# A change to a kernel

A Trainium2 kernel in raw Bass. Each change is traced through the code before it is run; then its result is given, and at the end why.

## The inputs

From the reference program:

~~~python
kernel_name = 'mk_cond_resid_d2_seqx_r2_6c9119'
~~~

The reference program's inputs, by name, type and shape:

~~~text
x: float32 [8, 1024, 512]
cond_1024: float32 [8, 512]
L0_cond_base_up: float32 [512, 512]
L0_cond_base_down: float32 [512, 512]
L0_cond_ln_gamma: float32 [512]
L0_cond_ln_beta: float32 [512]
L0_cond_W1: float32 [512, 512]
L0_cond_bias1: float32 [512]
L0_cond_W2: float32 [512, 16384]
L0_cond_bias2: float32 [16384]
L1_cond_Wx: float32 [512, 2048]
L1_cond_Wh: float32 [512, 2048]
L1_cond_b: float32 [2048]
~~~

## The kernel

This version passes the check below. Parts that the changes do not touch are left out, as marked.

~~~python
from contextlib import ExitStack
import concourse.bass as bass
from concourse import mybir
ALU = mybir.AluOpType
ACT = mybir.ActivationFunctionType
F32 = mybir.dt.float32
F16 = mybir.dt.float16
U32 = mybir.dt.uint32
AX_X = mybir.AxisListType.X
RMAX = bass.bass_isa.ReduceOp.max
P = 128
LN_EPS = 1e-5
H_SCALE = 2.0 ** 15
W_TOP = 2.0 ** 14
MAX_FLOOR = 2.0 ** -40
EXPONENT_BITS = 0x7F800000
def lowrank_mixer_then_lstm(nc, x, cond, base_up, base_down, ln_gamma, ln_beta, W1, bias1,
                            W2, bias2, Wx, Wh, b, out):
    NB, T, D = x.shape
    KC = D // P
    G = Wh.shape[1] // D
    R = W2.shape[1] // D // 4
    NG4 = G * D
    TB = 32
    NBLK = T // TB
    NCB = G * KC
    TOK = NB * TB
    TT = TOK // P
    BPT = NB // TT
    WCH = W2.shape[1] // 512
    DBL = 512 // R
    BR = NB * R
    assert (NB, KC, G, R, NCB, TT) == (8, 4, 4, 8, 16, 2) and D == 512
    adapt_dram = nc.dram_tensor("adapt_scratch", [WCH, NB, R, DBL], F32).ap()
    def lanes(w):
        return [w[P * q:P * (q + 1), :].rearrange("(B p) n -> p B n", p=32) for q in range(KC)]
    def in_lanes(ap):
        return ap.rearrange("a (q B p) -> a q B p", q=KC, B=KC)
    def lane_view(ap):
        return ap.rearrange("a (B q p) -> a q B p", q=KC, B=KC)
    with ExitStack() as ctx:
        def sb(name, shape, dt):
            return ctx.enter_context(nc.sbuf_tensor(name, shape, dt))
        def sem(name):
            return ctx.enter_context(nc.semaphore(name))
        banks = [ctx.enter_context(nc.psum_tensor(f"bank{i}", [P, 512], F32)) for i in range(8)]
        pace = {e: sem(f"pace_{e}") for e in ("sp", "pool", "dve")}
        ident = sb("ident", [P, P], F32)
        wh_hi = sb("wh_hi", [P, KC, NG4], F16)
        wh_lo = sb("wh_lo", [P, KC, NG4], F16)
        wx_l = sb("wx_l", [P, KC, NCB, P], F32)
        based = sb("based", [P, KC, D], F32)
        baseu = sb("baseu", [P, KC, D], F32)
        a2_c = sb("a2_c", [P, KC, BR], F32)
        b1_c = sb("b1_c", [P, KC, BR], F32)
        b2_t = sb("b2_t", [2 * BR, D], F32)
        a1_t = sb("a1_t", [2 * BR, D], F32)
        own = sb("own", [2 * BR, NB, TB], F32)
        bias_z = sb("bias_z", [P, NCB], F32)
        h0_z = sb("h0_z", [P, NCB, NB], F32)
        w_scale = sb("w_scale", [P, 1], F32)
        w_scale_h = sb("w_scale_h", [P, 1], F32)
        gate_scale = sb("gate_scale", [P, 1], F32)
        z_units = sb("z_units", [P, 1], F32)
        arena = sb("arena", [P, 24200], F32)
        at = [0]
        def take(parts, *dims):
            n = 1
            for d in dims:
                n *= d
            v = arena[0:parts, at[0]:at[0] + n]
            at[0] += n
            if len(dims) == 1:
                return v
            names = "abcd"[:len(dims)]
            return v.rearrange(f"z ({' '.join(names)}) -> z {' '.join(names)}", **dict(zip(names[1:], dims[1:])))
        wh32 = take(P, KC, NG4)
        wx32 = take(P, KC, NG4)
        bup = take(P, KC, D)
        w1_sb = take(P, KC, D)
        cond_sb = take(NB, D)
        cond_l = take(NB, D)
        gam = take(NB, D)
        bet = take(NB, D)
        cn = take(NB, D)
        cT = take(P, KC, NB)
        condT = take(P, KC, NB)
        b1_sb = take(P, KC)
        brow = take(NCB, P)
# ... lines 90 to 98 left out
        h0_t = take(P, 2, 8, 32)
        hidT = sb("hidT", [P, KC, NB], F32)
        ld_cond = sem("ld_cond")
        ld_small = sem("ld_small")
        ld_bias = sem("ld_bias")
        ld_w1 = sem("ld_w1")
        ld_wh = sem("ld_wh")
        ld_wx = sem("ld_wx")
        ld_bup = sem("ld_bup")
        ld_based = sem("ld_based")
        ident_zero = sem("ident_zero")
        ident_ok = sem("ident_ok")
        own_step = sem("own_step")
        ld_own = sem("ld_own")
        wx_ok = sem("wx_ok")
        ln_step = sem("ln_step")
        sdev_ok = sem("sdev_ok")
        cn_ok = sem("cn_ok")
        cT_ps = sem("cT_ps")
# ... lines 118 to 120 left out
        hid_ps = sem("hid_ps")
        hid_ok = sem("hid_ok")
        bup_ps = sem("bup_ps")
        bup_ok = sem("bup_ok")
        wmax_ok = sem("wmax_ok")
        wmax_all = sem("wmax_all")
        ws_step = sem("ws_step")
        whi_ok = sem("whi_ok")
        wlo_ok = sem("wlo_ok")
        bz_ok = sem("bz_ok")
        h0_zero = sem("h0_zero")
        h0_tr = sem("h0_tr")
        cond_l_ok = sem("cond_l_ok")
        h0_ps = sem("h0_ps")
        h0_ok = sem("h0_ok")
        with nc.Block() as block:
            @block.sync
            def _(sp):
                sp.dma_start(cond_sb, cond).then_inc(ld_cond, 16)
                sp.dma_start(gam, ln_gamma.partition_broadcast(NB)).then_inc(ld_small, 16)
                sp.dma_start(bet, ln_beta.partition_broadcast(NB)).then_inc(ld_small, 16)
                sp.dma_start(w1_sb, W1.rearrange("(c p) n -> p c n", p=P)).then_inc(ld_w1, 16)
                sp.dma_start(bup, base_up.rearrange("(c p) n -> p c n", p=P)).then_inc(ld_bup, 16)
                for q, rows in enumerate(lanes(Wh)):
                    sp.dma_start(wh32[32 * q:32 * q + 32], rows).then_inc(ld_wh, 16)
                for q, rows in enumerate(lanes(Wx)):
                    sp.dma_start(wx32[32 * q:32 * q + 32], rows).then_inc(ld_wx, 16)
                for q, rows in enumerate(lanes(base_down)):
                    sp.dma_start(based[32 * q:32 * q + 32], rows).then_inc(ld_based, 16)
                sp.wait_ge(ld_wx, 16 * KC)
                sp.wait_ge(ld_based, 16 * KC)
            @block.gpsimd
            def _(pool):
                nc.gpsimd.memset(ident[:], 0.0).then_inc(ident_zero, 1)
                pool.wait_ge(ident_zero, 1)
                nc.gpsimd.affine_select(out=ident[:], in_=ident[:], compare_op=ALU.not_equal, fill=1.0,
                                        base=0, pattern=[[-1, P]], channel_multiplier=1).then_inc(ident_ok, 1)
                nc.gpsimd.memset(own[0:BR], 1.0).then_inc(own_step, 1)
                pool.wait_ge(own_step, 1)
                nc.gpsimd.affine_select(out=own[0:BR], in_=own[0:BR], compare_op=ALU.is_ge, fill=0.0, base=0,
                                        pattern=[[-R, NB], [0, TB]], channel_multiplier=1).then_inc(own_step, 1)
                pool.wait_ge(own_step, 2)
                nc.gpsimd.affine_select(out=own[0:BR], in_=own[0:BR], compare_op=ALU.is_ge, fill=0.0, base=R - 1,
                                        pattern=[[R, NB], [0, TB]], channel_multiplier=-1).then_inc(own_step, 1)
                pool.wait_ge(own_step, 3)
                pool.dma_start(own[BR:2 * BR], own[0:BR]).then_inc(ld_own, 16)
                with nc.allow_non_contiguous_dma("512 bias values, once"):
                    pool.dma_start(b1_sb, bias1.rearrange("(c p) -> p c", p=P)).then_inc(ld_bias, 16)
                bv = b.rearrange("(g q h c p) -> h c g q p", g=G, q=KC, h=2, c=2)
                for h in range(2):
                    for c in range(2):
                        pool.dma_start(brow[8 * h + c:8 * h + c + 7:2, :].rearrange("g (q p) -> g q p", q=KC),
                                       bv[h, c]).then_inc(ld_bias, 16)
                pool.wait_ge(wmax_ok, 5)
                nc.gpsimd.partition_all_reduce(wexp, winv, P, RMAX).then_inc(wmax_all, 1)
                pool.wait_ge(ld_own, 16)
            @block.vector
            def _(dve):
                nc.vector.memset(banks[2][:], 0.0)
                nc.vector.memset(banks[3][:], 0.0).then_inc(h0_zero, 1)
                dve.wait_ge(ld_cond, 16)
                nc.vector.tensor_copy(lane_view(cond_l), in_lanes(cond_sb)).then_inc(cond_l_ok, 1)
                nc.vector.bn_stats(stats, cond_sb).then_inc(ln_step, 1)
                dve.wait_ge(ln_step, 1)
                nc.vector.bn_aggr(mv, stats).then_inc(ln_step, 1)
                dve.wait_ge(ln_step, 2)
                nc.vector.tensor_scalar(veps, mv[:, 1:2], LN_EPS, None, ALU.add).then_inc(ln_step, 1)
                dve.wait_ge(sdev_ok, 1)
                nc.vector.reciprocal(rstd, sdev).then_inc(ln_step, 1)
                dve.wait_ge(ln_step, 4)
                nc.vector.tensor_scalar(newt[:, 0:1], rstd, rstd, veps, ALU.mult, ALU.mult).then_inc(ln_step, 1)
                dve.wait_ge(ln_step, 5)
                nc.vector.tensor_scalar(newt[:, 1:2], newt[:, 0:1], -0.5, 1.5, ALU.mult, ALU.add).then_inc(ln_step, 1)
                dve.wait_ge(ln_step, 6)
                nc.vector.tensor_scalar(rstd, rstd, newt[:, 1:2], None, ALU.mult).then_inc(ln_step, 1)
                dve.wait_ge(ln_step, 7)
                nc.vector.tensor_scalar(cn, cond_sb, mv[:, 0:1], rstd, ALU.subtract, ALU.mult).then_inc(ln_step, 1)
                dve.wait_ge(ln_step, 8)
                dve.wait_ge(ld_small, 16 * 2)
                nc.vector.tensor_tensor(cn, cn, gam, ALU.mult).then_inc(ln_step, 1)
                dve.wait_ge(ln_step, 9)
                nc.vector.tensor_tensor(cn, cn, bet, ALU.add).then_inc(cn_ok, 1)
                dve.wait_ge(condT_ps, 1)
                nc.vector.tensor_copy(condT, banks[1][:, 0:KC * NB].rearrange("p (c n) -> p c n", c=KC)).then_inc(condT_ok, 1)
                dve.wait_ge(cT_ps, 1)
                nc.vector.tensor_copy(cT, banks[0][:, 0:KC * NB].rearrange("p (c n) -> p c n", c=KC)).then_inc(cT_ok, 1)
                for lc in range(KC):
                    dve.wait_ge(bup_ps, lc + 1)
                    nc.vector.tensor_scalar(lane_view(baseu[:, lc, :]), in_lanes(banks[4 + lc][:]), H_SCALE, None,
                                            ALU.mult).then_inc(bup_ok, 1)
                dve.wait_ge(ld_wh, 16 * KC)
                for kb in range(KC):
                    nc.vector.tensor_reduce(wmax[:, kb:kb + 1], wh32[:, kb, :], AX_X, ALU.max,
                                            apply_absolute_value=True).then_inc(wmax_ok, 1)
                dve.wait_ge(wmax_ok, 4)
                nc.vector.tensor_reduce(winv, wmax, AX_X, ALU.max).then_inc(wmax_ok, 1)
                dve.wait_ge(wmax_all, 1)
                nc.vector.tensor_scalar(wexp, wexp, MAX_FLOOR, None, ALU.max).then_inc(ws_step, 1)
                dve.wait_ge(ws_step, 1)
                nc.vector.tensor_scalar(wexp.bitcast(U32), wexp.bitcast(U32), EXPONENT_BITS, None,
# ... lines 221 to 223 left out
                dve.wait_ge(ws_step, 3)
                nc.vector.tensor_scalar(w_scale[:], winv, W_TOP, None, ALU.mult).then_inc(ws_step, 1)
                nc.vector.tensor_scalar(w_scale_h[:], winv, 0.5 * W_TOP, None, ALU.mult).then_inc(ws_step, 1)
                nc.vector.tensor_scalar(z_units[:], winv, W_TOP * H_SCALE, None, ALU.mult).then_inc(ws_step, 1)
                nc.vector.tensor_scalar(gate_scale[:], wexp, 1.0 / (W_TOP * H_SCALE), None, ALU.mult).then_inc(ws_step, 1)
                dve.wait_ge(ws_step, 7)
                for kb in range(KC):
                    for lo, hi, sc in ((0, 3 * D, w_scale_h), (3 * D, 4 * D, w_scale)):
                        nc.vector.tensor_scalar(wh_hi[:, kb, lo:hi], wh32[:, kb, lo:hi], sc[:, 0:1], None,
                                                ALU.mult).then_inc(whi_ok, 1)
                for kb in range(KC):
                    dve.wait_ge(whi_ok, 2 * kb + 2)
                    for lo, hi, sc in ((0, 3 * D, w_scale_h), (3 * D, 4 * D, w_scale)):
                        nc.vector.scalar_tensor_tensor(out=wh_lo[:, kb, lo:hi], in0=wh32[:, kb, lo:hi], scalar=sc[:, 0:1],
                                                       in1=wh_hi[:, kb, lo:hi], op0=ALU.mult,
                                                       op1=ALU.subtract).then_inc(wlo_ok, 1)
                nc.vector.tensor_scalar(bias_z[:], banks[1][:, 64:64 + NCB], z_units[:, 0:1], None,
                                        ALU.mult).then_inc(bz_ok, 1)
                dve.wait_ge(bz_ok, 1)
                for half in range(2):
                    nc.vector.tensor_scalar(bias_z[:, 8 * half:8 * half + 6], bias_z[:, 8 * half:8 * half + 6], 0.5, None,
                                            ALU.mult).then_inc(bz_ok, 1)
                dve.wait_ge(h0_ps, 1)
                for half in range(2):
                    nc.vector.transpose(h0_t[:, half].rearrange("p a b -> p (a b)"), banks[2 + half][:, 0:256]).then_inc(h0_tr, 1)
                dve.wait_ge(h0_tr, 2)
                for half in range(2):
                    nc.vector.tensor_scalar(h0_z[:, 8 * half:8 * half + 6, :], h0_t[:, half, 0:6, 0:NB], z_units[:, 0:1], 0.5,
                                            ALU.mult, ALU.mult).then_inc(h0_ok, 1)
                    nc.vector.tensor_scalar(h0_z[:, 8 * half + 6:8 * half + 8, :], h0_t[:, half, 6:8, 0:NB],
                                            z_units[:, 0:1], None, ALU.mult).then_inc(h0_ok, 1)
            @block.scalar
            def _(act):
                act.wait_ge(ln_step, 3)
                nc.scalar.activation(sdev, veps, ACT.Sqrt).then_inc(sdev_ok, 1)
                act.wait_ge(ld_bias, 16 * 5)
                for i in range(KC):
                    act.wait_ge(hid_ps, i + 1)
                    nc.scalar.activation(hidT[:, i, :], banks[0][:, 64 + i * NB:64 + (i + 1) * NB], ACT.Gelu,
                                         bias=b1_sb[:, i:i + 1]).then_inc(hid_ok, 1)
                act.wait_ge(ld_wx, 16 * KC)
                for kb in range(KC):
                    for g in range(G):
                        for half in range(2):
                            cb = 8 * half + 2 * g
                            src = wx32[:, kb, g * D:(g + 1) * D].rearrange("p (q h c l) -> p h c q l", q=KC, h=2, c=2)
                            nc.scalar.activation(wx_l[:, kb, cb:cb + 2, :].rearrange("p c (q l) -> p c q l", q=KC),
                                                 src[:, half], ACT.Copy, scale=0.5 if g < 3 else 1.0).then_inc(wx_ok, 1)
            @block.tensor
            def _(pe):
                pe.wait_ge(ident_ok, 1)
                pe.wait_ge(cond_l_ok, 1)
                for B in range(KC):
                    mm = nc.tensor.transpose(banks[1][:, B * NB:(B + 1) * NB], cond_l[:, B * P:(B + 1) * P], ident[0:NB, 0:NB])
                pe.wait_ge(ld_bias, 16 * 5)
                nc.tensor.transpose(banks[1][:, 64:64 + NCB], brow, ident[0:NCB, 0:NCB]).then_inc(condT_ps, 1)
                pe.wait_ge(ld_bup, 16)
                for lc in range(KC):
                    for kc in range(KC):
                        mm = nc.tensor.transpose(banks[4 + lc][:, kc * P:(kc + 1) * P], bup[:, kc, lc * P:(lc + 1) * P],
                                                 ident[:])
                    mm.then_inc(bup_ps, 1)
                pe.wait_ge(cn_ok, 1)
                for c in range(KC):
                    mm = nc.tensor.transpose(banks[0][:, c * NB:(c + 1) * NB], cn[:, c * P:(c + 1) * P], ident[0:NB, 0:NB])
                mm.then_inc(cT_ps, 1)
                pe.wait_ge(cT_ok, 1)
                pe.wait_ge(ld_w1, 16)
                for i in range(KC):
                    if i:
                        pe.wait_ge(hid_ok, i)
                    for c in range(KC):
                        mm = nc.tensor.matmul(banks[0][:, 64 + i * NB:64 + (i + 1) * NB], w1_sb[:, c, i * P:(i + 1) * P], cT[:, c, :],
                                              start=(c == 0), stop=(c == KC - 1))
                    mm.then_inc(hid_ps, 1)
                pe.wait_ge(condT_ok, 1)
                pe.wait_ge(ld_wh, 16 * KC)
                pe.wait_ge(h0_zero, 1)
                for half in range(2):
                    for kb in range(KC):
                        for q in range(KC):
                            mm = nc.tensor.matmul(
                                banks[2 + half][32 * q:32 * q + NB, 0:256], condT[:, kb, :],
                                wh32[:, kb, :].rearrange("p (g q c) -> p g q c", g=G, q=KC)[:, :, q, 64 * half:64 * half + 64],
                                start=(kb == 0), stop=(kb == KC - 1), tile_position=(0, 32 * q))
                mm.then_inc(h0_ps, 1)
        at[0] = 0
        NW = 4
        w2_sb = [take(P, KC, 512) for _ in range(NW)]
        b2_sb = [take(NB, 512) for _ in range(NW)]
        ad_sb = [take(NB, R, DBL) for _ in range(NW)]
        ld_w2 = [sem(f"ld_w2_{i}") for i in range(NW)]
        ad_ps = sem("ad_ps")
        ad_ok = sem("ad_ok")
        st_ad = [sem(f"st_ad_{i}") for i in range(NW)]
        w2_v = W2.rearrange("(c p) (w n) -> w p c n", p=P, n=512)
        bias2_v = bias2.rearrange("(w n) -> w n", n=512)
        with nc.Block() as block:
            @block.sync
            def _(sp):
                for i in range(NW):
                    sp.dma_start(w2_sb[i], w2_v[i]).then_inc(ld_w2[i], 16)
                    sp.dma_start(b2_sb[i], bias2_v[i].partition_broadcast(NB)).then_inc(ld_w2[i], 16)
                with sp.Fori(1, WCH // NW) as r:
                    for i in range(NW):
                        sp.wait_ge(ad_ok, (r - 1) * NW + (i + 1))
                        sp.sem_inc(pace["sp"], 1)
                        sp.dma_start(w2_sb[i], w2_v[bass.ds(r * NW + i, 1)].rearrange("a p c n -> p (a c) n")).then_inc(ld_w2[i], 16)
                        sp.dma_start(b2_sb[i], bias2_v[bass.ds(r * NW + i, 1), :].rearrange("a n -> (a n)").partition_broadcast(NB)
                                     ).then_inc(ld_w2[i], 16)
            @block.tensor
            def _(pe):
                def turn(r, first):
                    for i in range(NW):
                        pe.wait_ge(ld_w2[i], r * 32 + 32)
                        if i == 0 and not first:
                            pe.wait_ge(ad_ok, r * NW)
                        for c in range(KC):
                            mm = nc.tensor.matmul(banks[i][0:NB, :], hidT[:, c, :], w2_sb[i][:, c, :],
                                                  start=(c == 0), stop=(c == KC - 1))
                        mm.then_inc(ad_ps, 1)
                turn(0, True)
                with pe.Fori(1, WCH // NW) as r:
                    turn(r, False)
            @block.vector
            def _(dve):
                def turn(r, first):
                    for i in range(NW):
                        dve.wait_ge(ad_ps, r * NW + (i + 1))
                        if not first:
                            dve.wait_ge(st_ad[i], r * 16)
                        nc.vector.tensor_tensor(ad_sb[i].rearrange("b r d -> b d r"),
                                                banks[i][0:NB, :].rearrange("b (d r) -> b d r", r=R),
                                                b2_sb[i].rearrange("b (d r) -> b d r", r=R), ALU.add).then_inc(ad_ok, 1)
                turn(0, True)
                with dve.Fori(1, WCH // NW) as r:
                    turn(r, False)
            @block.scalar
            def _(act):
                with act.Fori(0, WCH // NW) as r:
                    for i in range(NW):
                        act.wait_ge(ad_ok, r * NW + (i + 1))
                        act.dma_start(adapt_dram[bass.ds(r * NW + i, 1)].rearrange("a b r d -> (a b) r d"),
                                      ad_sb[i]).then_inc(st_ad[i], 16)
                for i in range(NW):
                    act.wait_ge(st_ad[i], 16 * WCH // NW)
        at[0] = 0
        a2_t = take(BR, D)
        b1_t = take(BR, D)
        a1_raw = take(2 * BR, D)
        ld_nat = sem("ld_nat")
        ld_lane = sem("ld_lane")
        fac_ps = sem("fac_ps")
        fac_ok = sem("fac_ok")
        a1_ok = sem("a1_ok")
        with nc.Block() as block:
            @block.sync
            def _(sp):
                ad_v = adapt_dram.rearrange("(j q h) b r (c p) -> j h c (b r) q p", j=4, q=KC, c=2)
                for j, dst in ((1, b1_t), (3, b2_t[0:BR]), (3, b2_t[BR:2 * BR])):
                    sp.dma_start(dst.rearrange("r (w d) -> r w d", d=DBL),
                                 adapt_dram[8 * j:8 * j + 8].rearrange("w b r d -> (b r) w d")).then_inc(ld_nat, 16)
                for j, dst in ((2, a2_t), (0, a1_raw[0:BR]), (0, a1_raw[BR:2 * BR])):
                    for B in range(KC):
                        sp.dma_start(dst[:, B * P:(B + 1) * P].rearrange("r (q p) -> r q p", q=KC),
                                     ad_v[j, B // 2, B % 2]).then_inc(ld_lane, 16)
                sp.wait_ge(ld_nat, 16 * 3)
                sp.wait_ge(ld_lane, 16 * 3 * KC)
            @block.tensor
            def _(pe):
                pe.wait_ge(ld_nat, 16 * 3)
                pe.wait_ge(ld_lane, 16 * 3 * KC)
                for k in range(KC):
                    mm = nc.tensor.transpose(banks[0][:, k * BR:(k + 1) * BR], a2_t[:, k * P:(k + 1) * P], ident[0:BR, 0:BR])
                mm.then_inc(fac_ps, 1)
                for k in range(KC):
                    mm = nc.tensor.transpose(banks[1][:, k * BR:(k + 1) * BR], b1_t[:, k * P:(k + 1) * P], ident[0:BR, 0:BR])
                mm.then_inc(fac_ps, 1)
            @block.vector
            def _(dve):
                for i, dst in enumerate((a2_c, b1_c)):
                    dve.wait_ge(fac_ps, i + 1)
                    nc.vector.tensor_copy(dst[:], banks[i][:, 0:KC * BR].rearrange("p (k r) -> p k r", k=KC)).then_inc(fac_ok, 1)
                dve.wait_ge(ld_lane, 16 * 3 * KC)
                nc.vector.tensor_scalar(a1_t[:], a1_raw, H_SCALE, None, ALU.mult).then_inc(a1_ok, 1)
        at[0] = 0
        XS = 4
        xz = take(P, NCB, NB, 2 * TB)
        x2s = take(P, XS * KC, TOK)
        hs = take(P, KC, NB, 2 * TB)
        xn = take(P, TT, D)
        xl = take(P, TT, D)
        xT = take(P, KC, TOK)
        midT = take(P, KC, TOK)
# ... lines 418 to 432 left out
        def pair(name):
            return [sem(f"{name}0"), sem(f"{name}1")]
# ... lines 435 to 476 left out
        def mix_out(i):
            return mix_bank[i % 3]
        UM_AT, MID_AT, VM_AT, OUT_AT, MIX_END = 3, 4, 17, 18, 31
        TERMS = KC + 1
        def terms(base, s):
            return [i for i in range(TERMS * KC) if base + 2 * i // 3 == s]
        def last_step(base, k):
            return base + 2 * (TERMS * k + TERMS - 1) // 3
        with nc.Block() as block:
            @block.sync
            def _(sp):
                def load_x(m):
                    for bt in range(NB):
                        sp.dma_start(xn[TB * (bt % BPT):TB * (bt % BPT + 1), bt // BPT, :],
                                     x_v[bass.ds(m & (NBLK - 1), 1), bt].rearrange("m t d -> (m t) d")).then_inc(ld_xn, 16)
                def store_y(n, tt):
                    sp.wait_ge(y_ok, n * (TT * KC) + (tt * KC + KC + 1))
                    sp.sem_inc(pace["sp"], 1)
                    for i in range(BPT):
                        sp.dma_start(out_v[bass.ds((n + NBLK - 1) & (NBLK - 1), 1), tt * BPT + i].rearrange(
                            "m t d -> (m t) d"), y_n[tt][TB * i:TB * (i + 1), :]).then_inc(st_y, 16)
                    sp.wait_ge(st_y, n * (16 * NB) + 16 * BPT * (tt + 1))
                    sp.sem_inc(y_free[tt], 1)
                load_x(0)
                for m in range(1, 4):
                    sp.wait_ge(xl_ok, TT * m)
                    load_x(m)
                for tt in range(TT):
                    sp.sem_inc(y_free[tt], 1)
                with sp.Fori(0, NBLK) as n:
                    store_y(n, 0)
                    sp.wait_ge(xl_ok, n * TT + TT * 4)
                    sp.sem_inc(pace["sp"], 1)
                    load_x(n + 4)
                    store_y(n, 1)
                for tt in range(TT):
                    store_y(NBLK, tt)
                sp.wait_ge(ld_xn, 16 * NB * (NBLK + 4))
                sp.wait_ge(st_y, 16 * NB * (NBLK + 1))
            @block.gpsimd
            def _(pool):
                def x_lane(m, tt):
                    if tt == 0:
                        pool.wait_ge(ld_xn, m * (16 * NB) + 16 * NB)
                        if not isinstance(m, int) or m > 0:
                            pool.wait_ge(xT_ps, m * KC)
                        pool.sem_inc(pace["pool"], 1)
                    nc.gpsimd.tensor_copy(lane_view(xl[:, tt, :]), in_lanes(xn[:, tt, :])).then_inc(xl_ok, 1)
                def y_sum(n, k):
                    tt, B = k // KC, k % KC
                    if k == 0:
                        pool.wait_ge(hs_ok, n * TB + 2)
                    pool.wait_ge(y_ps, n * (TT * KC) + (k + 1))
                    nc.gpsimd.tensor_tensor(
                        y_t.rearrange("p (b t) -> p b t", t=TB),
                        hs_t[:, B * NB + tt * BPT:B * NB + (tt + 1) * BPT, bass.ds(((n + 1) & 1) * TB, TB)],
                        x2s_t[:, bass.ds(((n + 3) & (XS - 1)) * (KC * NB) + (B * NB + tt * BPT), BPT), :],
                        ALU.add).then_inc(y_add, 1)
                def keep_h(s, pos, t):
                    pool.wait_ge(h32_ok[0], t + 1)
                    pool.wait_ge(h32_ok[1], t + 1)
                    pool.sem_inc(pace["pool"], 1)
                    nc.gpsimd.tensor_copy(hs[:, :, :, bass.ds(pos, 1)].rearrange("p c b t -> p c (b t)"),
                                          hc[:, s & 1]).then_inc(hs_ok, 1)
                for m in range(3):
                    for tt in range(TT):
                        x_lane(m, tt)
                pool.wait_ge(state_ok, 7)
                pool.sem_inc(hs_ok, 2)
                with pool.Fori(0, NBLK) as n:
                    for s in range(TB):
                        if s % KC == 0:
                            y_sum(n, s // KC)
                        if s % KC == 2 and s // KC in (1, 3):
                            x_lane(n + 3, s // (2 * KC))
                        keep_h(s, (n & 1) * TB + s, n * TB + s)
                for k in range(TT * KC):
                    y_sum(NBLK, k)
            @block.tensor
            def _(pe):
                def mix(m, s):
                    if s < 2:
                        for B in (2 * s, 2 * s + 1):
# ... lines 560 to 566 left out
                            for tt in range(TT):
                                mm = nc.tensor.transpose(mix_out(B)[:, tt * P:(tt + 1) * P],
                                                         xl[:, tt, B * P:(B + 1) * P], ident[:])
                            mm.then_inc(xT_ps, 1)
                    if s == UM_AT:
                        pe.wait_ge(xT_ok, m * KC + KC)
                        for B in range(KC):
                            part = slice(BR * (B % 2), BR * (B % 2) + BR)
                            mm = nc.tensor.matmul(mix_out(4)[part, 0:TOK], a2_c[:, B, :], xT[:, B, :],
                                                  start=(B < 2), stop=(B >= 2), tile_position=(0, BR * (B % 2)))
                        mm.then_inc(um_ps, 1)
                    for i in terms(MID_AT, s):
                        lc, term = i // TERMS, i % TERMS
# ... lines 580 to 586 left out
                        else:
                            if lc == 0:
                                pe.wait_ge(um_ok, m + 1)
                            nc.tensor.matmul(mix_out(5 + lc)[:, 0:TOK], b2_t[:, lc * P:(lc + 1) * P],
                                             um.rearrange("p b t -> p (b t)"), start=False,
                                             stop=True).then_inc(mid_ps, 1)
                    if s == VM_AT:
                        pe.wait_ge(mid_ok, m * KC + KC)
                        for lc in range(KC):
                            part = slice(BR * (lc % 2), BR * (lc % 2) + BR)
                            mm = nc.tensor.matmul(mix_out(9)[part, 0:TOK], b1_c[:, lc, :], midT[:, lc, :],
                                                  start=(lc < 2), stop=(lc >= 2), tile_position=(0, BR * (lc % 2)))
                        mm.then_inc(vm_ps, 1)
                    for i in terms(OUT_AT, s):
                        B, term = i // TERMS, i % TERMS
# ... lines 602 to 608 left out
                        else:
                            if B == 0:
                                pe.wait_ge(vm_ok, m + 1)
                            nc.tensor.matmul(mix_out(10 + B)[:, 0:TOK], a1_t[:, B * P:(B + 1) * P],
                                             vm.rearrange("p b t -> p (b t)"), start=False,
                                             stop=True).then_inc(out_ps, 1)
                def project(m, s):
                    turn, kb = s // KC, s % KC
                    if kb == 0 and (turn > 0 or not isinstance(m, int) or m > 0):
                        pe.wait_ge(proj_ok, m * NCB + 2 * turn)
                    if s == 0:
                        pe.wait_ge(x2_ok, m * KC + KC)
# ... lines 621 to 627 left out
                def turn_y(n, k):
                    pe.wait_ge(y_add, n * (TT * KC) + (k + 1))
                    pe.wait_ge(y_ok, n * (TT * KC) + (k + 1))
                    nc.tensor.transpose(y_bank[:, 0:P], y_t, ident[:]).then_inc(y_ps, 1)
                def recur(parity, n_half, chunks, start=False, stop=False):
                    for kb in chunks:
                        for part in range(2):
                            for q in range(KC):
                                mm = nc.tensor.matmul(
                                    z_bank[n_half][32 * q:32 * q + 2 * NB, 0:256], h_st[:, parity, kb, :],
                                    wh_v[part][:, kb, :, q, 64 * n_half:64 * n_half + 64],
                                    start=(start and kb == chunks[0] and part == 0),
                                    stop=(stop and kb == chunks[-1] and part == 1), tile_position=(0, 32 * q))
                    return mm
# ... lines 642 to 671 left out
                def mix(m, s):
                    for B in (2 * s, 2 * s + 1) if s < 2 else ():
                        act.wait_ge(xT_ps, m * KC + (B + 1))
                        nc.scalar.activation(xT[:, B, :], mix_out(B)[:, 0:TOK], ACT.Copy).then_inc(xT_ok, 1)
                    for lc in range(KC):
                        if s == last_step(MID_AT, lc):
                            act.wait_ge(mid_ps, m * KC + (lc + 1))
                            nc.scalar.activation(midT[:, lc, :], mix_out(5 + lc)[:, 0:TOK], ACT.Gelu).then_inc(mid_ok, 1)
                def take_projection(m, turn):
                    for i in range(2):
                        cb = 2 * turn + i
                        act.wait_ge(proj_ps, m * NCB + (cb + 1))
                        nc.scalar.activation(xz[:, cb, :, bass.ds((m & 1) * TB, TB)],
                                             proj_bank[i][:, 0:TOK].rearrange("p (b t) -> p b t", t=TB), ACT.Identity,
                                             bias=bias_z[:, cb:cb + 1], scale=proj_s).then_inc(proj_ok, 1)
                def xz_step(pos):
                    nc.scalar.activation(xc[:], xz[:, :, :, bass.ds(pos, 1)].rearrange("p a b t -> p a (b t)"),
                                         ACT.Copy).then_inc(xc_ok, 1)
                def take_y(n, k):
                    tt, B = k // KC, k % KC
                    act.wait_ge(y_ps, n * (TT * KC) + (k + 2))
                    if B == 0:
                        act.wait_ge(y_free[tt], n + 1)
                    nc.scalar.activation(y_n[tt].rearrange("a (q B p) -> a B q p", q=KC, B=KC)[:, B],
                                         y_bank[:, 0:P].rearrange("a (q p) -> a q p", q=KC), ACT.Copy,
                                         scale=1.0 / H_SCALE).then_inc(y_ok, 1)
# ... lines 698 to 745 left out
                def to_lanes(half, t):
                    dve.wait_ge(z_ps[half], t + 1)
                    nc.vector.transpose(zt[half][:].rearrange("p a b -> p (a b)"),
                                        z_bank[half][:, 0:256]).then_inc(zt_ok[half], 1)
                def add_projection(half, t):
                    dve.wait_ge(zt_ok[half], t + 1)
                    nc.vector.tensor_tensor(u[half][:], zt[half][:, :, 0:NB],
                                            xc[:, 8 * half:8 * half + 8, :], ALU.add).then_inc(u_ok[half], 1)
                def add_low(half, t):
                    dve.wait_ge(u_ok[half], t + 1)
                    nc.vector.tensor_tensor(z[half][:], zt[half][:, :, NB:2 * NB], u[half][:],
                                            ALU.add).then_inc(z_ok[half], 1)
                def cell_parts(half, t):
                    dve.wait_ge(gt_ok[half], t + 1)
                    nc.vector.scalar_tensor_tensor(out=parts[half][:], in0=gt[half][:, 0:4, :], scalar=1.0,
                                                   in1=gt[half][:, 6:10, :], op0=ALU.add,
                                                   op1=ALU.mult).then_inc(parts_ok[half], 1)
                def new_cell(half, t):
                    dve.wait_ge(parts_ok[half], t + 1)
                    nc.vector.scalar_tensor_tensor(out=cell2[half], in0=parts[half][:, 2:4, :], scalar=0.5,
                                                   in1=parts[half][:, 0:2, :], op0=ALU.mult,
                                                   op1=ALU.add).then_inc(cell_ok[half], 1)
                def new_h(half, par, t):
                    ch = slice(2 * half, 2 * half + 2)
                    dve.wait_ge(tc_ok[half], t + 1)
                    nc.vector.tensor_tensor(h_st[:, 1 - par, ch, 0:NB], os_[half][:], tc[half][:], ALU.mult)
                    nc.vector.tensor_tensor(hc[:, par, ch, :], os_[half][:], tc[half][:],
                                            ALU.mult).then_inc(h32_ok[half], 1)
                def h_rest(half, par, t):
                    ch = slice(2 * half, 2 * half + 2)
                    dve.wait_ge(h32_ok[half], t + 1)
                    nc.vector.tensor_tensor(h_st[:, 1 - par, ch, NB:2 * NB], hc[:, par, ch, :],
                                            h_st[:, 1 - par, ch, 0:NB], ALU.subtract).then_inc(h_ok[half], 1)
# ... lines 779 to 814 left out
_INS = ['x', 'cond_1024', 'L0_cond_base_up', 'L0_cond_base_down', 'L0_cond_ln_gamma', 'L0_cond_ln_beta',
        'L0_cond_W1', 'L0_cond_bias1', 'L0_cond_W2', 'L0_cond_bias2', 'L1_cond_Wx', 'L1_cond_Wh', 'L1_cond_b']
_OUTS = [((8, 1024, 512), 'float32')]
def kernel(**inputs):
# ... lines 819 to 824 left out
    for name in _INS:
        a = _np.ascontiguousarray(inputs[name])
        arrays[f"in_{name}_dram"] = a
        args.append(nc.dram_tensor(f"in_{name}_dram", a.shape, _mybir.dt.from_np(a.dtype), kind="ExternalInput").ap())
    for i, (shape, dtype) in enumerate(_OUTS):
        dt = _mybir.dt.from_np(_np.dtype(dtype))
        args.append(nc.dram_tensor(f"out_{i}_dram", shape, dt, kind="ExternalOutput").ap())
# ... lines 832 to 836 left out
~~~

## The check

Each version is built for the chip and then run in the instruction-level simulator with its race detector on. The run must end, and the outputs must be finite and agree with the reference within bounds. A version can fail by a data race, a semaphore race, a deadlock, NaN or inf, wrong values, a read of memory that it has not written, or a refusal by the build. The simulator fills memory that was never written with NaN and refuses most reads of bytes that still belong to an earlier tile.

## Change 1, to the kernel above

~~~diff
--- before.py
+++ after.py
@@ -27,11 +27,9 @@
     TOK = NB * TB
     TT = TOK // P
     BPT = NB // TT
-    WCH = W2.shape[1] // 512
-    DBL = 512 // R
+    WT = 4 * KC
     BR = NB * R
     assert (NB, KC, G, R, NCB, TT) == (8, 4, 4, 8, 16, 2) and D == 512
-    adapt_dram = nc.dram_tensor("adapt_scratch", [WCH, NB, R, DBL], F32).ap()
     def lanes(w):
         return [w[P * q:P * (q + 1), :].rearrange("(B p) n -> p B n", p=32) for q in range(KC)]
     def in_lanes(ap):
@@ -62,7 +60,7 @@
         w_scale_h = sb("w_scale_h", [P, 1], F32)
         gate_scale = sb("gate_scale", [P, 1], F32)
         z_units = sb("z_units", [P, 1], F32)
-        arena = sb("arena", [P, 24200], F32)
+        arena = sb("arena", [P, 27400], F32)
         at = [0]
         def take(parts, *dims):
             n = 1
@@ -75,9 +73,16 @@
             names = "abcd"[:len(dims)]
             return v.rearrange(f"z ({' '.join(names)}) -> z {' '.join(names)}", **dict(zip(names[1:], dims[1:])))
         wh32 = take(P, KC, NG4)
-        wx32 = take(P, KC, NG4)
-        bup = take(P, KC, D)
-        w1_sb = take(P, KC, D)
+        wx32 = wh32
+        NW = 3
+        w2_sb = [take(P, KC, P * R) for _ in range(NW)]
+        bup, w1_sb = (w2_sb[2][:, 2 * i:2 * i + 2, :].rearrange("p a (b n) -> p (a b) n", b=2) for i in range(2))
+        fac = take(P, WT, BR)
+        bias_u = take(P, WT, R)
+        a2_n = take(P, KC, BR)
+        a1_n = take(P, KC, 2, BR)
+        b2_n = take(P, KC, 2, BR)
+        a2_t = take(BR, D)
         cond_sb = take(NB, D)
         cond_l = take(NB, D)
         gam = take(NB, D)
@@ -105,6 +110,13 @@
         ld_wh = sem("ld_wh")
         ld_wx = sem("ld_wx")
         ld_bup = sem("ld_bup")
+        ld_bias2 = sem("ld_bias2")
+        ld_w2 = [sem(f"ld_w2_{i}") for i in range(NW)]
+        ad_ps = sem("ad_ps")
+        ad_ok = sem("ad_ok")
+        fac_ok = sem("fac_ok")
+        fac_ps = sem("fac_ps")
+        lane_ok = sem("lane_ok")
         ld_based = sem("ld_based")
         ident_zero = sem("ident_zero")
         ident_ok = sem("ident_ok")
@@ -133,6 +145,7 @@
         cond_l_ok = sem("cond_l_ok")
         h0_ps = sem("h0_ps")
         h0_ok = sem("h0_ok")
+        w2_v = W2.rearrange("(c p) (w n) -> w p c n", p=P, n=P * R)
         with nc.Block() as block:
             @block.sync
             def _(sp):
@@ -143,11 +156,21 @@
                 sp.dma_start(bup, base_up.rearrange("(c p) n -> p c n", p=P)).then_inc(ld_bup, 16)
                 for q, rows in enumerate(lanes(Wh)):
                     sp.dma_start(wh32[32 * q:32 * q + 32], rows).then_inc(ld_wh, 16)
-                for q, rows in enumerate(lanes(Wx)):
-                    sp.dma_start(wx32[32 * q:32 * q + 32], rows).then_inc(ld_wx, 16)
+                for i in range(2):
+                    sp.dma_start(w2_sb[i], w2_v[i]).then_inc(ld_w2[i], 16)
+                sp.wait_ge(hid_ps, KC)
+                sp.wait_ge(bup_ps, KC)
+                sp.dma_start(w2_sb[2], w2_v[2]).then_inc(ld_w2[2], 16)
                 for q, rows in enumerate(lanes(base_down)):
                     sp.dma_start(based[32 * q:32 * q + 32], rows).then_inc(ld_based, 16)
-                sp.wait_ge(ld_wx, 16 * KC)
+                with sp.Fori(1, WT // NW) as r:
+                    for i in range(NW):
+                        sp.wait_ge(ad_ps, r * NW + (i + 1 - NW))
+                        sp.sem_inc(pace["sp"], 1)
+                        sp.dma_start(w2_sb[i], w2_v[bass.ds(r * NW + i, 1)].rearrange("a p c n -> p (a c) n")
+                                     ).then_inc(ld_w2[i], 16)
+                sp.wait_ge(ad_ps, WT - NW)
+                sp.dma_start(w2_sb[0], w2_v[WT - 1]).then_inc(ld_w2[0], 16)
                 sp.wait_ge(ld_based, 16 * KC)
             @block.gpsimd
             def _(pool):
@@ -171,9 +194,16 @@
                     for c in range(2):
                         pool.dma_start(brow[8 * h + c:8 * h + c + 7:2, :].rearrange("g (q p) -> g q p", q=KC),
                                        bv[h, c]).then_inc(ld_bias, 16)
+                    pool.dma_start(bias_u, bias2.rearrange("(w p r) -> p w r", p=P, r=R)).then_inc(ld_bias2, 16)
                 pool.wait_ge(wmax_ok, 5)
                 nc.gpsimd.partition_all_reduce(wexp, winv, P, RMAX).then_inc(wmax_all, 1)
                 pool.wait_ge(ld_own, 16)
+                pool.wait_ge(wlo_ok, 2 * KC)
+                pool.wait_ge(h0_ps, 1)
+                for q, rows in enumerate(lanes(Wx)):
+                    pool.dma_start(wx32[32 * q:32 * q + 32], rows).then_inc(ld_wx, 16)
+                pool.wait_ge(ld_wx, 16 * KC)
+                pool.wait_ge(ld_bias2, 16)
             @block.vector
             def _(dve):
                 nc.vector.memset(banks[2][:], 0.0)
@@ -252,6 +282,35 @@
                                             ALU.mult, ALU.mult).then_inc(h0_ok, 1)
                     nc.vector.tensor_scalar(h0_z[:, 8 * half + 6:8 * half + 8, :], h0_t[:, half, 6:8, 0:NB],
                                             z_units[:, 0:1], None, ALU.mult).then_inc(h0_ok, 1)
+                dve.wait_ge(ld_wx, 16 * KC)
+                for kb in range(KC):
+                    for g in range(G):
+                        for half in range(2):
+                            cb = 8 * half + 2 * g
+                            src = wx32[:, kb, g * D:(g + 1) * D].rearrange("p (q h c l) -> p h c q l", q=KC, h=2, c=2)
+                            nc.vector.tensor_scalar(wx_l[:, kb, cb:cb + 2, :].rearrange("p c (q l) -> p c q l", q=KC),
+                                                    src[:, half], 0.5 if g < 3 else 1.0, None, ALU.mult).then_inc(wx_ok, 1)
+                def add_bias(j, dst):
+                    dve.wait_ge(ad_ok, KC * (j + 1))
+                    nc.vector.tensor_tensor(dst.rearrange("p q (b r) -> p q b r", r=R),
+                                            fac[:, KC * j:KC * (j + 1), :].rearrange("p q (b r) -> p q b r", r=R),
+                                            bias_u[:, KC * j:KC * (j + 1), :].unsqueeze(2).to_broadcast([P, KC, NB, R]),
+                                            ALU.add).then_inc(fac_ok, 1)
+                dve.wait_ge(ld_bias2, 16)
+                for i in range(2):
+                    add_bias(0, a1_n[:, :, i, :])
+                add_bias(1, b1_c[:])
+                add_bias(2, a2_n)
+                for i in range(2):
+                    add_bias(3, b2_n[:, :, i, :])
+                dve.wait_ge(fac_ps, 1)
+                nc.vector.tensor_scalar(lane_view(a1_t[:]), in_lanes(banks[3][:]), H_SCALE, None, ALU.mult)
+                dve.wait_ge(fac_ps, 2)
+                nc.vector.tensor_copy(lane_view(a2_t), in_lanes(banks[0][0:BR, :])).then_inc(lane_ok, 1)
+                dve.wait_ge(fac_ps, 3)
+                nc.vector.tensor_copy(b2_t[:], banks[2][:])
+                dve.wait_ge(fac_ps, 4)
+                nc.vector.tensor_copy(a2_c[:], banks[1][:, 0:KC * BR].rearrange("p (k r) -> p k r", k=KC)).then_inc(lane_ok, 1)
             @block.scalar
             def _(act):
                 act.wait_ge(ln_step, 3)
@@ -261,14 +320,14 @@
                     act.wait_ge(hid_ps, i + 1)
                     nc.scalar.activation(hidT[:, i, :], banks[0][:, 64 + i * NB:64 + (i + 1) * NB], ACT.Gelu,
                                          bias=b1_sb[:, i:i + 1]).then_inc(hid_ok, 1)
-                act.wait_ge(ld_wx, 16 * KC)
-                for kb in range(KC):
-                    for g in range(G):
-                        for half in range(2):
-                            cb = 8 * half + 2 * g
-                            src = wx32[:, kb, g * D:(g + 1) * D].rearrange("p (q h c l) -> p h c q l", q=KC, h=2, c=2)
-                            nc.scalar.activation(wx_l[:, kb, cb:cb + 2, :].rearrange("p c (q l) -> p c q l", q=KC),
-                                                 src[:, half], ACT.Copy, scale=0.5 if g < 3 else 1.0).then_inc(wx_ok, 1)
+                def take_tile(w, i):
+                    act.wait_ge(ad_ps, w + 1)
+                    nc.scalar.activation(fac[:, bass.ds(w, 1), :].rearrange("p a n -> p (a n)"), banks[4 + i][:, 0:BR],
+                                         ACT.Copy).then_inc(ad_ok, 1)
+                with act.Fori(0, WT // NW) as r:
+                    for i in range(NW):
+                        take_tile(r * NW + i, i)
+                take_tile(WT - 1, 0)
             @block.tensor
             def _(pe):
                 pe.wait_ge(ident_ok, 1)
@@ -307,105 +366,43 @@
                                 wh32[:, kb, :].rearrange("p (g q c) -> p g q c", g=G, q=KC)[:, :, q, 64 * half:64 * half + 64],
                                 start=(kb == 0), stop=(kb == KC - 1), tile_position=(0, 32 * q))
                 mm.then_inc(h0_ps, 1)
-        at[0] = 0
-        NW = 4
-        w2_sb = [take(P, KC, 512) for _ in range(NW)]
-        b2_sb = [take(NB, 512) for _ in range(NW)]
-        ad_sb = [take(NB, R, DBL) for _ in range(NW)]
-        ld_w2 = [sem(f"ld_w2_{i}") for i in range(NW)]
-        ad_ps = sem("ad_ps")
-        ad_ok = sem("ad_ok")
-        st_ad = [sem(f"st_ad_{i}") for i in range(NW)]
-        w2_v = W2.rearrange("(c p) (w n) -> w p c n", p=P, n=512)
-        bias2_v = bias2.rearrange("(w n) -> w n", n=512)
-        with nc.Block() as block:
-            @block.sync
-            def _(sp):
+                def tile(w, turn, i):
+                    pe.wait_ge(ld_w2[i], turn * 16 + 16)
+                    if isinstance(turn, int) and turn == 0:
+                        pe.wait_ge(bup_ok, i + 1)
+                    else:
+                        pe.wait_ge(ad_ok, w + (1 - NW))
+                    for r in range(R):
+                        for c in range(KC):
+                            mm = nc.tensor.matmul(banks[4 + i][:, 0:BR].rearrange("p (b r) -> p b r", r=R)[:, :, r],
+                                                  w2_sb[i][:, c, :].rearrange("p (u r) -> p u r", r=R)[:, :, r],
+                                                  hidT[:, c, :], start=(c == 0), stop=(c == KC - 1))
+                    mm.then_inc(ad_ps, 1)
+                pe.wait_ge(hid_ok, KC)
                 for i in range(NW):
-                    sp.dma_start(w2_sb[i], w2_v[i]).then_inc(ld_w2[i], 16)
-                    sp.dma_start(b2_sb[i], bias2_v[i].partition_broadcast(NB)).then_inc(ld_w2[i], 16)
-                with sp.Fori(1, WCH // NW) as r:
+                    tile(i, 0, i)
+                with pe.Fori(1, WT // NW) as turn:
                     for i in range(NW):
-                        sp.wait_ge(ad_ok, (r - 1) * NW + (i + 1))
-                        sp.sem_inc(pace["sp"], 1)
-                        sp.dma_start(w2_sb[i], w2_v[bass.ds(r * NW + i, 1)].rearrange("a p c n -> p (a c) n")).then_inc(ld_w2[i], 16)
-                        sp.dma_start(b2_sb[i], bias2_v[bass.ds(r * NW + i, 1), :].rearrange("a n -> (a n)").partition_broadcast(NB)
-                                     ).then_inc(ld_w2[i], 16)
-            @block.tensor
-            def _(pe):
-                def turn(r, first):
-                    for i in range(NW):
-                        pe.wait_ge(ld_w2[i], r * 32 + 32)
-                        if i == 0 and not first:
-                            pe.wait_ge(ad_ok, r * NW)
-                        for c in range(KC):
-                            mm = nc.tensor.matmul(banks[i][0:NB, :], hidT[:, c, :], w2_sb[i][:, c, :],
-                                                  start=(c == 0), stop=(c == KC - 1))
-                        mm.then_inc(ad_ps, 1)
-                turn(0, True)
-                with pe.Fori(1, WCH // NW) as r:
-                    turn(r, False)
-            @block.vector
-            def _(dve):
-                def turn(r, first):
-                    for i in range(NW):
-                        dve.wait_ge(ad_ps, r * NW + (i + 1))
-                        if not first:
-                            dve.wait_ge(st_ad[i], r * 16)
-                        nc.vector.tensor_tensor(ad_sb[i].rearrange("b r d -> b d r"),
-                                                banks[i][0:NB, :].rearrange("b (d r) -> b d r", r=R),
-                                                b2_sb[i].rearrange("b (d r) -> b d r", r=R), ALU.add).then_inc(ad_ok, 1)
-                turn(0, True)
-                with dve.Fori(1, WCH // NW) as r:
-                    turn(r, False)
-            @block.scalar
-            def _(act):
-                with act.Fori(0, WCH // NW) as r:
-                    for i in range(NW):
-                        act.wait_ge(ad_ok, r * NW + (i + 1))
-                        act.dma_start(adapt_dram[bass.ds(r * NW + i, 1)].rearrange("a b r d -> (a b) r d"),
-                                      ad_sb[i]).then_inc(st_ad[i], 16)
-                for i in range(NW):
-                    act.wait_ge(st_ad[i], 16 * WCH // NW)
-        at[0] = 0
-        a2_t = take(BR, D)
-        b1_t = take(BR, D)
-        a1_raw = take(2 * BR, D)
-        ld_nat = sem("ld_nat")
-        ld_lane = sem("ld_lane")
-        fac_ps = sem("fac_ps")
-        fac_ok = sem("fac_ok")
-        a1_ok = sem("a1_ok")
-        with nc.Block() as block:
-            @block.sync
-            def _(sp):
-                ad_v = adapt_dram.rearrange("(j q h) b r (c p) -> j h c (b r) q p", j=4, q=KC, c=2)
-                for j, dst in ((1, b1_t), (3, b2_t[0:BR]), (3, b2_t[BR:2 * BR])):
-                    sp.dma_start(dst.rearrange("r (w d) -> r w d", d=DBL),
-                                 adapt_dram[8 * j:8 * j + 8].rearrange("w b r d -> (b r) w d")).then_inc(ld_nat, 16)
-                for j, dst in ((2, a2_t), (0, a1_raw[0:BR]), (0, a1_raw[BR:2 * BR])):
-                    for B in range(KC):
-                        sp.dma_start(dst[:, B * P:(B + 1) * P].rearrange("r (q p) -> r q p", q=KC),
-                                     ad_v[j, B // 2, B % 2]).then_inc(ld_lane, 16)
-                sp.wait_ge(ld_nat, 16 * 3)
-                sp.wait_ge(ld_lane, 16 * 3 * KC)
-            @block.tensor
-            def _(pe):
-                pe.wait_ge(ld_nat, 16 * 3)
-                pe.wait_ge(ld_lane, 16 * 3 * KC)
+                        tile(turn * NW + i, turn, i)
+                tile(WT - 1, WT // NW, 0)
+                pe.wait_ge(bz_ok, 1)
+                pe.wait_ge(h0_tr, 2)
+                pe.wait_ge(fac_ok, 2)
                 for k in range(KC):
-                    mm = nc.tensor.transpose(banks[0][:, k * BR:(k + 1) * BR], a2_t[:, k * P:(k + 1) * P], ident[0:BR, 0:BR])
+                    mm = nc.tensor.transpose(banks[3][:, k * P:(k + 1) * P], a1_n[:, k].rearrange("p a b -> p (a b)"), ident[:])
                 mm.then_inc(fac_ps, 1)
+                pe.wait_ge(fac_ok, 4)
                 for k in range(KC):
-                    mm = nc.tensor.transpose(banks[1][:, k * BR:(k + 1) * BR], b1_t[:, k * P:(k + 1) * P], ident[0:BR, 0:BR])
+                    mm = nc.tensor.transpose(banks[0][0:BR, k * P:(k + 1) * P], a2_n[:, k], ident[:])
                 mm.then_inc(fac_ps, 1)
-            @block.vector
-            def _(dve):
-                for i, dst in enumerate((a2_c, b1_c)):
-                    dve.wait_ge(fac_ps, i + 1)
-                    nc.vector.tensor_copy(dst[:], banks[i][:, 0:KC * BR].rearrange("p (k r) -> p k r", k=KC)).then_inc(fac_ok, 1)
-                dve.wait_ge(ld_lane, 16 * 3 * KC)
-                nc.vector.tensor_scalar(a1_t[:], a1_raw, H_SCALE, None, ALU.mult).then_inc(a1_ok, 1)
+                pe.wait_ge(fac_ok, 6)
+                for k in range(KC):
+                    mm = nc.tensor.transpose(banks[2][:, k * P:(k + 1) * P], b2_n[:, k].rearrange("p a b -> p (a b)"), ident[:])
+                mm.then_inc(fac_ps, 1)
+                pe.wait_ge(lane_ok, 1)
+                for k in range(KC):
+                    mm = nc.tensor.transpose(banks[1][:, k * BR:(k + 1) * BR], a2_t[:, k * P:(k + 1) * P], ident[0:BR, 0:BR])
+                mm.then_inc(fac_ps, 1)
         at[0] = 0
         XS = 4
         xz = take(P, NCB, NB, 2 * TB)
~~~

### Trace

1. Hunks in the diff's order.
- The constants `WCH`, `DBL` and the DRAM scratch `adapt_dram` go; `WT = 4 * KC` = 16 arrives.
- `arena` grows from 24200 to 27400 fp32 per partition.
- `wx32 = wh32` becomes an alias. Three W2 slots appear; `bup` and `w1_sb` alias slot 2. `fac`, `bias_u`, `a2_n`, `a1_n`, `b2_n`, `a2_t` are taken.
- Semaphores `ld_bias2`, `ld_w2[0..2]`, `ad_ps`, `ad_ok`, `fac_ok`, `fac_ps`, `lane_ok` are new or moved.
- The sync stream drops the Wx load and streams W2 tiles.
- The gpsimd stream adds a `bias_u` load, and the Wx load behind two waits.
- The vector stream takes over the `wx_l` scaling, adds biases, and evacuates banks 0 to 3.
- The scalar stream copies banks 4 to 6 into `fac`.
- The tensor stream makes transposed W2 products and the final transposes. Two blocks vanish.

2. Arena, in fp32: `wh32` 8192, W2 slots 12288, `fac` 1024, `bias_u` 128, `a2_n` 256, `a1_n` 512, `b2_n` 512, `a2_t` 512, giving 23424. Five [8,512] pieces add 2560, `cT` and `condT` 64, `b1_sb` 4, `brow` 128, `h0_t` 512, making 26692. That leaves 708 for the small statistics in lines partly left out. The growth is 12800 bytes per partition; the later buffers are left out, so no full SBUF total can be formed.

3. Aliased slot 2: can W2 tile 2 overwrite `bup` or `w1_sb` early? `sp.wait_ge(hid_ps, KC)` and `sp.wait_ge(bup_ps, KC)` stand before that load. `hid_ps` 4 follows the last matmul on `w1_sb`; `bup_ps` 4 the last transpose of `bup`. The view `w2_sb[2][:, 2*i:2*i+2, :]` is [128,2,1024], seen as [128,4,512]. Closed.

4. Aliased `wx32`: readers of `wh32` are the reductions, the `wh_hi` and `wh_lo` passes and the h0 matmuls. `pool.wait_ge(wlo_ok, 2 * KC)` needs all eight residual instructions, which wait in turn on `whi_ok` up to 8; `pool.wait_ge(h0_ps, 1)` covers the PE. The scaling on the vector engine waits for `ld_wx` 64 from four loads. No early overwrite remains.

5. W2 ring. The sync loop covers r = 1..4. First trip r=1, i=0: `ad_ps >= 1`, then tile 3 into slot 0, which tile 0 has left. Middle r=2, i=1: `ad_ps >= 5`, tile 7 into slot 1, after tile 4. Last r=4, i=2: `ad_ps >= 12`, tile 14 after tile 11. Then `ad_ps >= 13`, tile 15 into slot 0 after tile 12. Slot 0 receives six loads, 96, and `tile(WT - 1, 5, 0)` waits for 5*16+16 = 96. Each load on a slot is behind consumption of the previous one, so no two are in flight on one semaphore.

6. Banks 4 to 6. At turn 0 `pe.wait_ge(bup_ok, i + 1)` frees bank 4+i from the `baseu` scaling. At w=3 the wait is `ad_ok >= 1`, at w=7 it is 5, at w=15 it is 13: always the previous user's copy. Each group over c finishes before the next r group opens, so clearing the bank's bits leaves earlier data intact, as the Trainium skill's PSUM page states. The act copy waits `ad_ps >= w + 1`; its 15 loop trips and one tail cover all 16.

7. Layout: old column index is (w*64+d)*8+r; new is (w*128+u)*8+r. `fac[u, w, b*8+r]` matches. `a1_n` and `b2_n` duplicate the 64 rows into 128 after transposition. Lane views agree with the old `ad_v` order, (q h c p) with B = 2h+c.

8. Final transposes. Bank 3 waits `h0_tr` 2 and `fac_ok` 2; bank 0 waits `fac_ok` 4, with `hid_ok` 4 already waited; bank 2 waits `fac_ok` 6; bank 1 waits `lane_ok` 1, and `bz_ok` 1 covers its earlier reader. The vector side's six increments come in the same order: two for a1, one each for b1 and a2, two for b2. The 1 to 4 values of `fac_ps` pair up. No cycle: the PE needs the vector engine, which needs `ld_wx`, which needs `wlo_ok` and `h0_ps`, all earlier.

9. `bias_u`: who writes it, and how often? The added line `pool.dma_start(bias_u, bias2.rearrange("(w p r) -> p w r", p=P, r=R)).then_inc(ld_bias2, 16)` is indented level with `for c in range(2):`, hence one level inside `for h in range(2):`. It does not sit in the earlier `with` body.
Trip h=0: two `brow` loads, then a `bias_u` load. Trip h=1: two more `brow` loads, then a second `bias_u` load of the same bytes. `ld_bias2` therefore reaches 32.

10. Is the second write ordered after the first? Between them the gpsimd stream has only `brow` loads and no wait on `ld_bias2`. The DMA page of the Trainium skill says that two DMAs through the same engine are not ordered and that only the completion semaphore orders them. Both write all 128 x 16 x 8 values, so a write-after-write pair is unordered.

11. Does the reader close it? `dve.wait_ge(ld_bias2, 16)` asks for half of 32. The same page warns that two DMAs in flight on one semaphore can fill a count together, so 16 proves neither load complete. `add_bias` then reads `bias_u` while the second load may still be writing. The pool's `pool.wait_ge(ld_bias2, 16)` is no stronger. The `ld_wx` wait delays the vector engine in time but comes from other DMAs, which prove nothing about these. Values would be the same bytes, so numbers alone would stay right.

12. Operands elsewhere: `add_bias` uses three free dimensions with a stride-0 middle, and the vector engine reads only SBUF there; the PSUM copies have one PSUM input each. None of these adds a fault.

13. The fault is the doubled `bias_u` load. On every schedule two unordered DMAs write the same SBUF bytes, and the later read is unordered against one of them. The half-count wait on `ld_bias2` alone proves neither load complete, and it is reached much later, at the vector engine's bias adds. The write pair is met first, so a reported data race is expected, with a semaphore race as the nearest alternative.

Verdict before the run: it fails with a data race (chance of passing: 10 in 100).

### Result

The version failed with a data race.

~~~text
RaceCondition: Single-core race (core 0)
WRITE(arena) without proper synchronization with prior op WRITE(arena) that updates ld_bias2 to 16, but this WRITE only waited on ld_bias2 >= 0. Both are SDMA packets (numbered per (queue, engine) ring, over the whole run, in the order their producers registered them): prior is packets on SWDGE queue 0 (qPoolDynamic) engines 0,1,2,3,4,5,6,7,8,9,10,11,12,13,14,15 (#4 on engine 0); current is packets on SWDGE queue 0 (qPoolDynamic) engines 0,1,2,3,4,5,6,7,8,9,10,11,12,13,14,15 (#7 on engine 0): same ring (engine 0), but no packet from #4 up to (not including) #7 carries DMB or WB, and a bit on t [cut]
Prior Instruction I-128 :  PL DMACopy out=[dt.float32@arena_set+21504:[[27400, 128], [8, 16], [1, 8]]] in=[dt.float32@in_L0_cond_bias2_dram_set:[[8, 128], [1024, 16], [1, 8]]] queue=qPoolDynamic mode=Copy oob_is_err=True cce_op=AluOpType.bypass single_packet=False ant_dge_precooked=False  update:S[ld_bias2]+=16
Current Instruction I-131 :  PL DMACopy out=[dt.float32@arena_set+21504:[[27400, 128], [8, 16], [1, 8]]] in=[dt.float32@in_L0_cond_bias2_dram_set:[[8, 128], [1024, 16], [1, 8]]] queue=qPoolDynamic mode=Copy oob_is_err=True cce_op=AluOpType.bypass single_packet=False ant_dge_precooked=False  update:S[ld_bias2]+=16
~~~

## Trying a fix

Steps 9 and 10 found this fault: I-128 and I-131 are the `h` = 0 and `h` = 1 loads of `bias_u`, at `arena` offset 21504. The current write waited only on `ld_bias2 >= 0`; the message is cut. The repair is to issue one load.

~~~diff
--- before.py
+++ after.py
@@ -195,5 +195,5 @@
                         pool.dma_start(brow[8 * h + c:8 * h + c + 7:2, :].rearrange("g (q p) -> g q p", q=KC),
                                        bv[h, c]).then_inc(ld_bias, 16)
-                    pool.dma_start(bias_u, bias2.rearrange("(w p r) -> p w r", p=P, r=R)).then_inc(ld_bias2, 16)
+                pool.dma_start(bias_u, bias2.rearrange("(w p r) -> p w r", p=P, r=R)).then_inc(ld_bias2, 16)
                 pool.wait_ge(wmax_ok, 5)
                 nc.gpsimd.partition_all_reduce(wexp, winv, P, RMAX).then_inc(wmax_all, 1)
~~~

With the load outside `for h in range(2):`, `bias_u` has one writer and `ld_bias2` ends at 16, so both waits for 16 count the whole load before `add_bias` reads. No space or other count changes. The risk is a fault that the early stop hid, in the aliased slots, the PSUM reuse or the factor layout; steps 3 to 8 hold for these on a recount, so a pass is likely. Chance of passing: 87 in 100.

The patched version passed the check.

The pass confirms the cause: the patch cures the fault, since `bias_u` now has one writer and both waits on `ld_bias2` count all of it. Of those two waits only the vector engine's stands before the `add_bias` reads; the pool's stands at the end of its own stream. The patch gives up only the repeated load, keeps the rest of the change, and adds no wait. The printed lines show no second place to mend. The run tests the kernel as a whole, so it does not prove each hunk alone; the patched version was not run on a chip.

## Why change 1 failed

The deciding rule is in the DMA page of the Trainium skill: the writes of two DMAs to the same bytes are not ordered by sharing a queue or an engine; the ordering a kernel author has is the first one's completion semaphore, and here nothing waits on it before the second is issued. Before the change, each reload of a `b2_sb` slot stood behind a wait on `ad_ok`, which followed the last use of that slot.

On a chip the reported pair is harmless, since both DMAs write the same bytes. The half count is weak alone, but `dve.wait_ge(ld_wx, 16 * KC)` comes before the reads: by the same page all 16 engines post for an SWDGE DMA, and each increment lands only after that engine's earlier writes. So likely only the checker objects (not run).

The trace in hindsight. The trace's prediction was right. Step 9 decided it, by reading the indentation and counting the two loads; step 10 supplied the missing order.

One claim in step 11 is false: the `ld_wx` wait "comes from other DMAs, which prove nothing about these". By the DMA page, each of the 16 engines' increments is a strongly ordered write behind that engine's earlier writes, so the full 64 does cover both `bias_u` loads on the chip. The page's warning about shared counts applies to `ld_bias2` alone. With it fall, on the chip, step 11's read "while the second load may still be writing" and step 13's "the later read is unordered against one of them".

What fills step 2's remainder of 708 stands partly in left-out lines. Step 6's "15 loop trips" are five trips of three copies each; the total of 16 copies is right.

To carry over. When a change adds a one-off DMA beside a nested loop, read its indentation, count how often it is issued, and compare 16 times that count with every wait on its semaphore. Raising the waits to the larger count does not order two issues that write the same bytes; a wait between them does, and a single issue leaves no pair to order.
